# A change to a kernel

A Trainium2 kernel in raw Bass. Each change is traced through the code before it is run; then its result is given, and at the end why.

## The inputs

From the reference program:

~~~python
kernel_name = 'mk_adaln_d1_jaxref_r8_b8add2'
~~~

The reference program's inputs, by name, type and shape:

~~~text
L0_attn_x: float32 [8, 512, 128]
L0_attn_W_in: float32 [256, 128]
L0_attn_conv_w: float32 [128, 3]
L0_attn_W_x: float32 [96, 128]
L0_attn_W_dt: float32 [128, 64]
L0_attn_b_dt: float32 [128]
L0_attn_A_log: float32 [128, 16]
L0_attn_D_param: float32 [128]
L0_attn_W_C: float32 [128, 16]
L0_attn_W_out: float32 [128, 128]
L0_ffn_gate_w: float32 [2, 128]
L0_ffn_w1: float32 [2, 128, 512]
L0_ffn_b1: float32 [2, 512]
L0_ffn_w2: float32 [2, 512, 128]
L0_ffn_b2: float32 [2, 128]
L0_ffn_sw1: float32 [128, 512]
L0_ffn_sb1: float32 [512]
L0_ffn_sw2: float32 [512, 128]
L0_ffn_sb2: float32 [128]
L0_c: float32 [8, 128]
L0_wmod: float32 [128, 768]
~~~

## The kernel

This version passes the check below.

~~~python
from contextlib import ExitStack
import numpy as np
import concourse.bass as bass
from concourse import mybir
FP32 = mybir.dt.float32
ALU = mybir.AluOpType
ACT = mybir.ActivationFunctionType
BATCH, T, D = 8, 512, 128
STATES, RANK, HIDDEN, EXPERTS = 16, 64, 512, 2
NETS = EXPERTS + 1
HCH = HIDDEN // 128
TILES = NETS * HCH
PAIR = 2
GROUPS = STATES // PAIR
ADDS = GROUPS - 1
LN_EPS, DT_EPS, GATE_FLOOR = 1e-5, 1e-5, 0.25
A_RING = 3
BU_RING = 4
S_RING = 4
G_RING = 3
EARLY_TILES = 5
LATE_TILES = TILES - EARLY_TILES
POOL_GROUPS = (0, 3, 6)
DVE_GROUPS = tuple(g for g in range(GROUPS) if g not in POOL_GROUPS)
COLS = {}
_at = 0
for _name, _n in (("conv", 3), ("b_dt", 1), ("a_log", STATES), ("d", 1), ("b1", TILES), ("b2", NETS),
                  ("c", BATCH), ("gate", EXPERTS)):
    COLS[_name] = (_at, _at + _n)
    _at += _n
N_COLS = _at
CHUNKS = T // 128
AHEAD = 2
X_LOADS = [(0, 1), (1, 2), (2, 4), (4, 6), (6, 8)]
XN_BANKS = 3
PE_TAPS = 2
TAPS = 3
DT_RING = 2
def adaln_kernel(nc, x, xT, cols, conv_rows, wsq, wmod, wlow, w1, w2, ident, b_dram, outT):
    ctx = ExitStack()
    with ctx:
        def sb(name, shape, dt=FP32):
            return ctx.enter_context(nc.sbuf_tensor(name, shape, dt))
        def sem(name):
            return ctx.enter_context(nc.semaphore(name))
        cols_sb = sb("cols_sb", [128, N_COLS])
        wsq_sb = sb("wsq_sb", [128, 3 * D + STATES])
        wmod_sb = sb("wmod_sb", [128, 6 * D])
        wlow_sb = sb("wlow_sb", [RANK, 4 * D])
        w1_sb = sb("w1_sb", [128, NETS, HIDDEN])
        w2_sb = sb("w2_sb", [128, NETS, HCH, D])
        ident_sb = sb("ident_sb", [128, 128])
        conv_rep = sb("conv_rep", [128, TAPS, D])
        w_taps = sb("w_taps", [128, TAPS, D])
        cen = sb("cen", [128, 128])
        mean_mat = sb("mean_mat", [128, 128])
        gate_diff = sb("gate_diff", [128, 1])
        gate_rep = sb("gate_rep", [128, 128])
        m_dt = sb("m_dt", [128, D])
        m_c = sb("m_c", [128, D])
        a_pos = sb("a_pos", [128, STATES])
        a_neg = sb("a_neg", [128, STATES])
        b2_sum = sb("b2_sum", [128, 1])
        b2_gb = sb("b2_gb", [128, BATCH])
        c_silu = sb("c_silu", [128, BATCH])
        mod = sb("mod", [128, 6, BATCH])
        g_sign = sb("g_sign", [128, 2, BATCH])
        g_size = sb("g_size", [128, 2, BATCH])
        ones_col = sb("ones_col", [128, 1])
        eps_col = sb("eps_col", [128, 1])
        def col(name, i=0, n=1):
            return cols_sb[:, COLS[name][0] + i:COLS[name][0] + i + n]
        w_xc, w_z, w_out = (wsq_sb[:, k * D:(k + 1) * D] for k in range(3))
        w_b = wsq_sb[:, 3 * D:3 * D + STATES]
        x_res = sb("x_res", [128, BATCH * T])
        xs_all = sb("xs_all", [128, BATCH * T])
        zs_all = sb("zs_all", [128, BATCH * T])
        conv_all, h1_all = xs_all, zs_all
        a_stats = sb("a_stats", [128, BATCH * CHUNKS, 6])
        a_mean = sb("a_mean", [128, BATCH * CHUNKS])
        a_diff = sb("a_diff", [128, BATCH * CHUNKS])
        a_var = sb("a_var", [128, BATCH * CHUNKS])
        a_rstd = sb("a_rstd", [128, BATCH * CHUNKS])
        half_neg = sb("half_neg", [128, BATCH * CHUNKS])
        dt_ring = sb("dt_ring", [128, DT_RING, T])
        dt_log = sb("dt_log", [128, T])
        u_two = sb("u_two", [128, 2, T])
        b_sb = sb("b_sb", [STATES, T])
        b_rep = sb("b_rep", [128, GROUPS, PAIR, T])
        bu_ring = sb("bu_ring", [128, BU_RING, PAIR, T])
        s_ring = sb("s_ring", [128, S_RING, PAIR, T])
        x_tok = s_ring[:].rearrange("p r s t -> p (r s t)").rearrange("p (b c d) -> p b c d", b=BATCH, c=CHUNKS)
        s_acc = sb("s_acc", [128, PAIR, T])
        s_sum = sb("s_sum", [128, T])
        y_sb = sb("y_sb", [128, T])
        x2_two = sb("x2_two", [128, 2, T])
        sq2 = sb("sq2", [128, T])
        rstd_sb = sb("rstd_sb", [128, T])
        x2_norm = sb("x2_norm", [128, T])
        h2 = sb("h2", [128, NETS, T])
        g_ring = sb("g_ring", [128, G_RING, T])
        net_sb = sb("net_sb", [128, T])
        out_sb = sb("out_sb", [128, T])
        bank = ctx.enter_context(nc.psum_tensor("bank", [128, 8, 512], FP32))
        prep = bank[:, 3, :]
        u_ps, var_bank, b_bank = bank[:, 3, :], bank[:, 4, :], bank[0:STATES, 5, :]
        net_out, misc = bank[:, 6, :], bank[:, 7, :]
        ld_cols, ld_wsq, ld_wmod, ld_wlow = sem("ld_cols"), sem("ld_wsq"), sem("ld_wmod"), sem("ld_wlow")
        ld_w1, ld_w2, ld_ident, ld_xT = sem("ld_w1"), sem("ld_w2"), sem("ld_ident"), sem("ld_xT")
        ld_conv, taps_set = sem("ld_conv"), sem("taps_set")
        ld_x = [sem(f"ld_x_{n}") for n in range(len(X_LOADS))]
        cen_set, consts_set, gate_sub, gate_set = sem("cen_set"), sem("consts_set"), sem("gate_sub"), sem("gate_set")
        cond_done, mod_mm, mod_step, mod_done = sem("cond_done"), sem("mod_mm"), sem("mod_step"), sem("mod_done")
        low_mm, low_done, a_exp_done, a_ready = sem("low_mm"), sem("low_done"), sem("a_exp_done"), sem("a_ready")
        stats_done, moments_done, rstd_done = sem("stats_done"), sem("moments_done"), sem("rstd_done")
        xn_done, xnt_mm, h1_done, xc_mm, z_mm = sem("xn_done"), sem("xnt_mm"), sem("h1_done"), sem("xc_mm"), sem("z_mm")
        conv_mid, conv_done, zs_done, xs_done = sem("conv_mid"), sem("conv_done"), sem("zs_done"), sem("xs_done")
        b_mm, b_copied, b_stored, dt_mm = sem("b_mm"), sem("b_copied"), sem("b_stored"), sem("dt_mm")
        b_loaded = [sem(f"b_loaded_{g}") for g in range(GROUPS)]
        dt_abs, dt_relu, dt_exp, dt_ln, dt_done = (sem("dt_abs"), sem("dt_relu"), sem("dt_exp"), sem("dt_ln"),
                                                   sem("dt_done"))
        u_done, u_copied, decay_done, scan_done = sem("u_done"), sem("u_copied"), sem("decay_done"), sem("scan_done")
        bu_dve, bu_pool, added, sum_done = sem("bu_dve"), sem("bu_pool"), sem("added"), sem("sum_done")
        last_added = sem("last_added")
        c_mm, cs_done, y_done, o_mm = sem("c_mm"), sem("cs_done"), sem("y_done"), sem("o_mm")
        attn_done, x2_done, cen2_mm, sq2_done = sem("attn_done"), sem("x2_done"), sem("cen2_mm"), sem("sq2_done")
        var2_mm, ln2_done, rstd2_done = sem("var2_mm"), sem("ln2_done"), sem("rstd2_done")
        xn2_done, h2_done, gate_mm = sem("xn2_done"), sem("h2_done"), sem("gate_mm")
        first_done, second_done = sem("first_done"), sem("second_done")
        hid_mm, hid_done, net_mm, net_scaled = sem("hid_mm"), sem("hid_done"), sem("net_mm"), sem("net_scaled")
        out_done, stored = sem("out_done"), sem("stored")
        LAST = BATCH - 1
        def seq(tile, b):
            return tile[:, b * T:(b + 1) * T]
        def hidden_bank(n):
            return bank[:, 4 + n % 2, :]
        def wait_bu(eng, i, g):
            if g in POOL_GROUPS:
                eng.wait_ge(bu_pool, len(POOL_GROUPS) * i + POOL_GROUPS.index(g) + 1)
            else:
                eng.wait_ge(bu_dve, len(DVE_GROUPS) * i + DVE_GROUPS.index(g) + 1)
        def wait_bu_slot(eng, i, g):
            before = GROUPS * i + g - BU_RING
            if before >= 0:
                eng.wait_ge(scan_done, PAIR * before + PAIR)
        block = ctx.enter_context(nc.Block())
        @block.sync
        def _(sp):
            x_v = x.rearrange("b (c p) d -> p b c d", p=128)
            def load_x(n):
                first, end = X_LOADS[n]
                sp.dma_start(x_tok[:, first:end], x_v[:, first:end]).then_inc(ld_x[n], 16)
            def store_b(p):
                sp.wait_ge(b_copied, p + 1)
                sp.dma_start(b_dram[p], b_sb[:]).then_inc(b_stored, 16)
            def spread_b(p, g):
                if g == 0:
                    sp.wait_ge(b_stored, 16 * (p + 1))
                if p > 0:
                    wait_bu(sp, p - 1, g)
                rows = b_dram[p, PAIR * g:PAIR * g + PAIR, :].partition_broadcast(128)
                sp.dma_start(b_rep[:, g], rows).then_inc(b_loaded[g], 16)
            def store_out(f):
                sp.wait_ge(out_done, f + 1)
                sp.dma_start(outT[:, f * T:(f + 1) * T], out_sb[:]).then_inc(stored, 16)
            load_x(0)
            sp.dma_start(ident_sb[:], ident).then_inc(ld_ident, 16)
            load_x(1)
            sp.dma_start(wsq_sb[:], wsq).then_inc(ld_wsq, 16)
            sp.dma_start(conv_rep[:], conv_rows.partition_broadcast(128)).then_inc(ld_conv, 16)
            load_x(2)
            sp.dma_start(wlow_sb[:], wlow).then_inc(ld_wlow, 16)
            load_x(3)
            load_x(4)
            sp.dma_start(w1_sb[:], w1).then_inc(ld_w1, 16)
            sp.dma_start(w2_sb[:], w2).then_inc(ld_w2, 16)
            sp.dma_start(x_res[:], xT).then_inc(ld_xT, 16)
            store_b(0)
            for g in range(GROUPS):
                spread_b(0, g)
            store_b(1)
            for i in range(BATCH + 2):
                for g in range(GROUPS):
                    if i + 1 < BATCH:
                        spread_b(i + 1, g)
                    if g == 4 and 0 <= i - 2:
                        store_out(i - 2)
                if i + 2 < BATCH:
                    store_b(i + 2)
            sp.wait_ge(stored, 16 * BATCH)
        @block.tensor
        def _(pe):
            def transposes(b):
                pe.wait_ge(xn_done, CHUNKS * (b + 1))
                if b >= XN_BANKS:
                    pe.wait_ge(h1_done, b - XN_BANKS + 1)
                for c in range(CHUNKS):
                    last = nc.tensor.transpose(bank[:, b % XN_BANKS, c * 128:(c + 1) * 128], x_tok[:, b, c], ident_sb[:])
                last.then_inc(xnt_mm, 1)
            def project(b):
                pe.wait_ge(h1_done, b + 1)
                out = bank[:, 4 + b % 2, :]
                if b - 2 >= PE_TAPS:
                    pe.wait_ge(conv_done, 2 * (b - 1 - PE_TAPS))
                elif b >= 2:
                    pe.wait_ge(xs_done, b - 1)
                if b >= PE_TAPS:
                    nc.tensor.matmul(out, w_xc, seq(h1_all, b), start=True, stop=True).then_inc(xc_mm, 1)
                else:
                    if b == 0:
                        pe.wait_ge(taps_set, 1)
                    h1 = seq(h1_all, b)
                    nc.tensor.matmul(out, w_taps[:, 1], h1, start=True, stop=False)
                    nc.tensor.matmul(out[:, 1:T], w_taps[:, 0], h1[:, 0:T - 1], start=False, stop=False)
                    nc.tensor.matmul(out[:, 0:T - 1], w_taps[:, 2], h1[:, 1:T], start=False, stop=True).then_inc(xc_mm, 1)
                if b >= 2:
                    pe.wait_ge(zs_done, b - 1)
                nc.tensor.matmul(bank[:, 6 + b % 2, :], w_z, seq(h1_all, b), start=True, stop=True).then_inc(z_mm, 1)
            pe.wait_ge(ld_wmod, 16)
            pe.wait_ge(cond_done, 1)
            for m in range(6):
                last = nc.tensor.matmul(prep[:, m * BATCH:(m + 1) * BATCH], wmod_sb[:, m * D:(m + 1) * D], c_silu[:],
                                        start=True, stop=True)
            last.then_inc(mod_mm, 1)
            pe.wait_ge(ld_ident, 16)
            for b in range(AHEAD):
                transposes(b)
            pe.wait_ge(ld_wlow, 16)
            nc.tensor.matmul(prep[:, D:2 * D], wlow_sb[:, 0:D], wlow_sb[:, D:2 * D], start=True, stop=True)
            nc.tensor.matmul(prep[:, 2 * D:3 * D], wlow_sb[:, 2 * D:3 * D], wlow_sb[:, 3 * D:4 * D],
                             start=True, stop=True).then_inc(low_mm, 1)
            pe.wait_ge(ld_wsq, 16)
            for b in range(BATCH):
                project(b)
                if b + AHEAD < BATCH:
                    transposes(b + AHEAD)
                if b == 1:
                    pe.wait_ge(mod_step, 1)
                    pe.wait_ge(low_done, 2)
                    pe.wait_ge(xs_done, 1)
                    nc.tensor.matmul(prep[0:STATES], w_b, seq(xs_all, 0), start=True, stop=True).then_inc(b_mm, 1)
                if b == 2:
                    pe.wait_ge(b_copied, 1)
                    nc.tensor.matmul(prep, m_dt[:], seq(xs_all, 0), start=True, stop=True).then_inc(dt_mm, 1)
            pe.wait_ge(ld_w1, 16)
            pe.wait_ge(ld_w2, 16)
            pe.wait_ge(gate_set, 1)
            pe.wait_ge(cen_set, 2)
            pe.wait_ge(conv_done, 2 * (BATCH - PE_TAPS))
            pe.wait_ge(xs_done, BATCH)
            pe.wait_ge(zs_done, BATCH)
            def b_projection(p, f):
                if f >= 0:
                    pe.wait_ge(hid_done, TILES * (f + 1))
                elif p > 1:
                    pe.wait_ge(b_copied, p)
                nc.tensor.matmul(b_bank, w_b, seq(xs_all, p), start=True, stop=True).then_inc(b_mm, 1)
            def dt_projection(p, j):
                if j >= 0:
                    pe.wait_ge(first_done, j + 1)
                elif p > 1:
                    pe.wait_ge(dt_done, p)
                nc.tensor.matmul(misc, m_dt[:], seq(xs_all, p), start=True, stop=True).then_inc(dt_mm, 1)
            def c_projection(j):
                pe.wait_ge(dt_done, min(j + 3, BATCH))
                if j >= 1:
                    pe.wait_ge(first_done, j)
                nc.tensor.matmul(misc, m_c[:], seq(xs_all, j), start=True, stop=True).then_inc(c_mm, 1)
            def out_projection(j):
                pe.wait_ge(y_done, j + 1)
                nc.tensor.matmul(misc, w_out, y_sb[:], start=True, stop=True).then_inc(o_mm, 1)
            def centre2(j):
                pe.wait_ge(x2_done, j + 1)
                nc.tensor.matmul(misc, cen[:], x2_two[:, j % 2], start=True, stop=True).then_inc(cen2_mm, 1)
            def variance2(j):
                pe.wait_ge(sq2_done, j + 1)
                if j > 0:
                    pe.wait_ge(hid_done, TILES * j - 1)
                nc.tensor.matmul(var_bank, mean_mat[:], sq2[:], start=True, stop=True).then_inc(var2_mm, 1)
            def gate(j):
                pe.wait_ge(h2_done, j + 1)
                pe.wait_ge(xn2_done, j + 1)
                nc.tensor.matmul(misc, gate_rep[:], h2[:, 0], start=True, stop=True).then_inc(gate_mm, 1)
            def hidden(b, t):
                n = TILES * b + t
                if t == 0:
                    pe.wait_ge(h2_done, b + 1)
                if t == HCH:
                    pe.wait_ge(first_done, b + 1)
                if t == 2 * HCH:
                    pe.wait_ge(second_done, b + 1)
                if n >= 2:
                    pe.wait_ge(hid_done, n - 1)
                if t == 1:
                    pe.wait_ge(b_copied, min(b + 4, BATCH))
                e, m = divmod(t, HCH)
                nc.tensor.matmul(hidden_bank(n), w1_sb[:, e, m * 128:(m + 1) * 128], h2[:, e],
                                 start=True, stop=True).then_inc(hid_mm, 1)
            def output(b, t):
                n = TILES * b + t
                if t == 0 and b > 0:
                    pe.wait_ge(net_scaled, b)
                pe.wait_ge(hid_done, n + 1)
                e, m = divmod(t, HCH)
                nc.tensor.matmul(net_out, w2_sb[:, e, m], g_ring[:, n % G_RING],
                                 start=(t == 0), stop=(t == TILES - 1)).then_inc(net_mm, 1)
            def expert_tile(b, t):
                hidden(b, t)
                if t:
                    output(b, t - 1)
                if t == TILES - 1:
                    output(b, t)
            for i in range(BATCH + 2):
                j, f = i - 1, i - 2
                mix, rest = 0 <= j < BATCH, 0 <= f
                for s in range(STATES):
                    if i == 0 and s == 1:
                        b_projection(1, f)
                        dt_projection(1, j)
                    if mix and s == 2:
                        c_projection(j)
                    if mix and s == 5:
                        out_projection(j)
                    if mix and s == 7:
                        centre2(j)
                    if mix and s == 8:
                        variance2(j)
                    if i + 2 < BATCH and s == 8:
                        b_projection(i + 2, f)
                    if rest and s < LATE_TILES:
                        expert_tile(f, EARLY_TILES + s)
                    if mix and s == 11:
                        gate(j)
                    if mix and s >= STATES - EARLY_TILES:
                        expert_tile(j, s - (STATES - EARLY_TILES))
                    if i + 2 < BATCH and s == 13:
                        dt_projection(i + 2, j)
        @block.scalar
        def _(act):
            act.dma_start(cols_sb[:], cols).then_inc(ld_cols, 16)
            act.dma_start(wmod_sb[:], wmod).then_inc(ld_wmod, 16)
            act.wait_ge(ld_cols, 16)
            nc.scalar.activation(c_silu[:], col("c", 0, BATCH), ACT.Silu).then_inc(cond_done, 1)
            def modulate(b):
                act.wait_ge(xnt_mm, b + 1)
                nc.scalar.activation(seq(h1_all, b), bank[:, b % XN_BANKS, :], ACT.Identity, bias=mod[:, 0, b:b + 1],
                                     scale=mod[:, 1, b:b + 1]).then_inc(h1_done, 1)
            def middle_tap(b):
                act.wait_ge(xc_mm, b + 1)
                nc.scalar.activation(seq(conv_all, b), bank[:, 4 + b % 2, :], ACT.Copy,
                                     scale=col("conv", 1)).then_inc(conv_mid, 1)
            def silu_z(b):
                act.wait_ge(z_mm, b + 1)
                nc.scalar.activation(seq(zs_all, b), bank[:, 6 + b % 2, :], ACT.Silu).then_inc(zs_done, 1)
            def silu_conv(b):
                act.wait_ge(conv_done, 2 * (b - PE_TAPS) + 2)
                nc.scalar.activation(seq(xs_all, b), seq(conv_all, b), ACT.Silu).then_inc(xs_done, 1)
            def silu_xc(b):
                act.wait_ge(xc_mm, b + 1)
                nc.scalar.activation(seq(xs_all, b), bank[:, 4 + b % 2, :], ACT.Silu).then_inc(xs_done, 1)
            def copy_b(p, projected):
                act.wait_ge(b_mm, p + 1)
                if p > 0:
                    act.wait_ge(b_stored, 16 * p)
                nc.scalar.activation(b_sb[:], projected, ACT.Copy).then_inc(b_copied, 1)
            def dt_absolute(p, projected):
                act.wait_ge(dt_mm, p + 1)
                if p > 0:
                    act.wait_ge(dt_done, p)
                nc.scalar.activation(dt_log[:], projected, ACT.Abs, bias=col("b_dt")).then_inc(dt_abs, 1)
            def dt_exponential(p):
                act.wait_ge(dt_abs, p + 1)
                nc.scalar.activation(dt_log[:], dt_log[:], ACT.Exp, scale=-1.0).then_inc(dt_exp, 1)
            def dt_positive(p, projected):
                act.wait_ge(dt_abs, p + 1)
                nc.scalar.activation(projected, projected, ACT.Relu, bias=col("b_dt")).then_inc(dt_relu, 1)
            def dt_logarithm(p):
                act.wait_ge(dt_exp, p + 1)
                nc.scalar.activation(dt_log[:], dt_log[:], ACT.Ln, bias=ones_col[:]).then_inc(dt_ln, 1)
            def copy_u(p):
                act.wait_ge(u_done, p + 1)
                if p > 0:
                    act.wait_ge(bu_dve, len(DVE_GROUPS) * p)
                nc.scalar.activation(u_ps, u_two[:, p % 2], ACT.Copy).then_inc(u_copied, 1)
            def decay(q):
                i, n = divmod(q, STATES)
                if n == 0:
                    act.wait_ge(dt_done, i + 1)
                if q >= A_RING:
                    act.wait_ge(scan_done, q - A_RING + 1)
                nc.scalar.activation(bank[:, q % A_RING, :], dt_ring[:, i % DT_RING], ACT.Exp,
                                     scale=a_neg[:, n:n + 1]).then_inc(decay_done, 1)
            act.wait_ge(mod_done, 1)
            for b in range(AHEAD):
                modulate(b)
            for b in range(BATCH):
                if b > PE_TAPS:
                    silu_conv(b - 1)
                if b < PE_TAPS:
                    silu_xc(b)
                else:
                    middle_tap(b)
                silu_z(b)
                if b + AHEAD < BATCH:
                    modulate(b + AHEAD)
                if b == 2:
                    copy_b(0, prep[0:STATES])
                if b == 3:
                    dt_absolute(0, prep)
                    dt_positive(0, prep)
                    act.wait_ge(consts_set, 3)
                    nc.scalar.preload_act_table_set("natural_log_exp_and_others")
                    dt_exponential(0)
                    nc.scalar.activation(a_pos[:], col("a_log", 0, STATES), ACT.Exp).then_inc(a_exp_done, 1)
                    dt_logarithm(0)
                    act.wait_ge(a_exp_done, 1)
                    nc.scalar.activation(a_neg[:], a_pos[:], ACT.Copy, scale=-1.0).then_inc(a_ready, 1)
                if b == 6:
                    copy_u(0)
            silu_conv(BATCH - 1)
            nc.scalar.preload_act_table_set("natural_log_exp_and_others")
            act.wait_ge(a_ready, 1)
            decay(0)
            decay(1)
            def square2(j):
                act.wait_ge(cen2_mm, j + 1)
                nc.scalar.activation(sq2[:], misc, ACT.Square).then_inc(sq2_done, 1)
            def rstd2(j):
                act.wait_ge(var2_mm, j + 1)
                nc.scalar.activation(var_bank, var_bank, ACT.Ln, bias=eps_col[:]).then_inc(ln2_done, 1)
                act.wait_ge(ln2_done, j + 1)
                if j > 0:
                    act.wait_ge(xn2_done, j)
                nc.scalar.activation(rstd_sb[:], var_bank, ACT.Exp, scale=-0.5).then_inc(rstd2_done, 1)
            def modulate2(j):
                act.wait_ge(xn2_done, j + 1)
                if j > 0:
                    act.wait_ge(hid_mm, TILES * (j - 1) + HCH)
                    act.wait_ge(first_done, j)
                    act.wait_ge(second_done, j)
                nc.scalar.activation(h2[:, 0], x2_norm[:], ACT.Identity, bias=mod[:, 3, j:j + 1],
                                     scale=mod[:, 4, j:j + 1]).then_inc(h2_done, 1)
            def relu(b, t):
                n = TILES * b + t
                act.wait_ge(hid_mm, n + 1)
                if n >= G_RING:
                    act.wait_ge(net_mm, n - G_RING + 1)
                nc.scalar.activation(g_ring[:, n % G_RING], hidden_bank(n), ACT.Relu,
                                     bias=col("b1", t)).then_inc(hid_done, 1)
            def scale_net(f):
                act.wait_ge(net_mm, TILES * f + TILES)
                if f > 0:
                    act.wait_ge(out_done, f)
                nc.scalar.activation(net_sb[:], net_out, ACT.Identity, bias=b2_gb[:, f:f + 1],
                                     scale=mod[:, 5, f:f + 1]).then_inc(net_scaled, 1)
            for i in range(BATCH + 2):
                j, f = i - 1, i - 2
                mix, rest = 0 <= j < BATCH, 0 <= f
                for s in range(STATES):
                    q = STATES * i + s + A_RING - 1
                    if q < STATES * BATCH:
                        decay(q)
                    if i == 0 and s == 2:
                        copy_b(1, b_bank)
                    if i == 0 and s == 3:
                        dt_absolute(1, misc)
                        dt_exponential(1)
                        dt_positive(1, misc)
                        dt_logarithm(1)
                    if rest and s < LATE_TILES:
                        relu(f, EARLY_TILES + s)
                    if mix and s == 7:
                        square2(j)
                    if rest and s == 7:
                        scale_net(f)
                    if mix and s == 9:
                        rstd2(j)
                    if mix and s == 10:
                        modulate2(j)
                    if mix and s >= STATES - EARLY_TILES:
                        relu(j, s - (STATES - EARLY_TILES))
                    if i + 2 < BATCH and s == 10:
                        copy_b(i + 2, b_bank)
                    if i + 1 < BATCH and s == 12:
                        copy_u(i + 1)
                    if i + 2 < BATCH and s == 14:
                        dt_absolute(i + 2, misc)
                    if i + 2 < BATCH and s == 15:
                        dt_exponential(i + 2)
                        dt_positive(i + 2, misc)
                    if 1 <= i and i + 1 < BATCH and s == 0:
                        dt_logarithm(i + 1)
        @block.vector
        def _(dve):
            nc.vector.memset(ones_col[:], 1.0).then_inc(consts_set, 1)
            nc.vector.memset(eps_col[:], LN_EPS).then_inc(consts_set, 1)
            nc.vector.memset(mean_mat[:], 1.0 / D).then_inc(cen_set, 1)
            nc.vector.memset(half_neg[:], -0.5).then_inc(consts_set, 1)
            dve.wait_ge(ld_ident, 16)
            nc.vector.tensor_scalar(cen[:], ident_sb[:], 1.0 / D, None, ALU.subtract).then_inc(cen_set, 1)
            def statistics(n):
                first, end = X_LOADS[n]
                dve.wait_ge(ld_x[n], 16)
                for b in range(first, end):
                    for c in range(CHUNKS):
                        last = nc.vector.bn_stats(a_stats[:, CHUNKS * b + c], x_tok[:, b, c])
                last.then_inc(stats_done, 1)
                g = slice(CHUNKS * first, CHUNKS * end)
                even, odd = a_stats[:, g, 0:3], a_stats[:, g, 3:6]
                dve.wait_ge(stats_done, n + 1)
                nc.vector.tensor_tensor(a_mean[:, g], even[:, :, 1], odd[:, :, 1], ALU.add)
                nc.vector.tensor_tensor(a_diff[:, g], even[:, :, 1], odd[:, :, 1], ALU.subtract)
                nc.vector.scalar_tensor_tensor(a_var[:, g], even[:, :, 2], D * LN_EPS, odd[:, :, 2],
                                               ALU.add, ALU.add).then_inc(moments_done, 1)
                dve.wait_ge(moments_done, 3 * n + 1)
                nc.vector.tensor_scalar(a_mean[:, g], a_mean[:, g], 0.5, None, ALU.mult)
                nc.vector.scalar_tensor_tensor(a_diff[:, g], a_diff[:, g], 0.25, a_diff[:, g],
                                               ALU.mult, ALU.mult).then_inc(moments_done, 1)
                dve.wait_ge(moments_done, 3 * n + 2)
                nc.vector.scalar_tensor_tensor(a_var[:, g], a_var[:, g], 1.0 / D, a_diff[:, g],
                                               ALU.mult, ALU.add).then_inc(moments_done, 1)
            def normalise(b):
                for n, (first, end) in enumerate(X_LOADS):
                    if first <= b < end:
                        dve.wait_ge(rstd_done, n + 1)
                for c in range(CHUNKS):
                    at = CHUNKS * b + c
                    nc.vector.tensor_scalar(x_tok[:, b, c], x_tok[:, b, c], a_mean[:, at:at + 1],
                                            a_rstd[:, at:at + 1], ALU.subtract, ALU.mult).then_inc(xn_done, 1)
            def convolve(b):
                xc, out = bank[:, 4 + b % 2, :], seq(conv_all, b)
                dve.wait_ge(conv_mid, b - PE_TAPS + 1)
                nc.vector.scalar_tensor_tensor(out[:, 1:T], xc[:, 0:T - 1], col("conv", 0), out[:, 1:T],
                                               ALU.mult, ALU.add).then_inc(conv_done, 1)
                dve.wait_ge(conv_done, 2 * (b - PE_TAPS) + 1)
                nc.vector.scalar_tensor_tensor(out[:, 0:T - 1], xc[:, 1:T], col("conv", 2), out[:, 0:T - 1],
                                               ALU.mult, ALU.add).then_inc(conv_done, 1)
            def modulation():
                dve.wait_ge(mod_mm, 1)
                dve.wait_ge(ld_cols, 16)
                mps = prep[:, 0:6 * BATCH].rearrange("p (m b) -> p m b", b=BATCH)
                nc.vector.tensor_copy(mod[:], mps).then_inc(mod_step, 1)
                nc.vector.tensor_tensor(b2_sum[:], col("b2", 0), col("b2", 1), ALU.add).then_inc(mod_step, 1)
                dve.wait_ge(mod_step, 2)
                gates, scales = mod[:, 2:6:3], mod[:, 1:5:3]
                nc.vector.tensor_scalar(scales, scales, 1.0, None, ALU.add).then_inc(mod_step, 1)
                nc.vector.tensor_scalar(g_sign[:], gates, 0.0, 2.0, ALU.is_ge, ALU.mult).then_inc(mod_step, 1)
                nc.vector.tensor_scalar(g_size[:], gates, -1.0, GATE_FLOOR, ALU.mult, ALU.max).then_inc(mod_step, 1)
                nc.vector.tensor_tensor(b2_sum[:], b2_sum[:], col("b2", 2), ALU.add).then_inc(mod_step, 1)
                dve.wait_ge(mod_step, 6)
                nc.vector.tensor_tensor(g_size[:], gates, g_size[:], ALU.max).then_inc(mod_step, 1)
                dve.wait_ge(mod_step, 7)
                nc.vector.scalar_tensor_tensor(gates, g_sign[:], -1.0, g_size[:], ALU.add, ALU.mult).then_inc(mod_step, 1)
                dve.wait_ge(mod_step, 8)
                nc.vector.tensor_scalar(b2_gb[:], mod[:, 5], b2_sum[:], None, ALU.mult).then_inc(mod_done, 1)
            def low_products():
                dve.wait_ge(low_mm, 1)
                nc.vector.tensor_copy(m_dt[:], prep[:, D:2 * D]).then_inc(low_done, 1)
                nc.vector.tensor_copy(m_c[:], prep[:, 2 * D:3 * D]).then_inc(low_done, 1)
                nc.vector.tensor_tensor(gate_diff[:], col("gate", 0), col("gate", 1), ALU.subtract).then_inc(gate_sub, 1)
                dve.wait_ge(gate_sub, 1)
                nc.vector.tensor_copy(gate_rep[:], gate_diff[:].to_broadcast([128, 128])).then_inc(gate_set, 1)
            def dt_sum(p, projected):
                dve.wait_ge(dt_ln, p + 1)
                dve.wait_ge(dt_relu, p + 1)
                if p >= DT_RING:
                    dve.wait_ge(decay_done, STATES * (p - DT_RING + 1))
                    dve.wait_ge(u_done, p - DT_RING + 1)
                nc.vector.scalar_tensor_tensor(dt_ring[:, p % DT_RING], dt_log[:], DT_EPS, projected,
                                               ALU.add, ALU.add).then_inc(dt_done, 1)
            statistics(0)
            modulation()
            statistics(1)
            normalise(0)
            statistics(2)
            normalise(1)
            low_products()
            normalise(2)
            normalise(3)
            statistics(3)
            normalise(4)
            normalise(5)
            statistics(4)
            normalise(6)
            for b in range(PE_TAPS, BATCH):
                convolve(b)
                if b == PE_TAPS:
                    normalise(7)
                    dt_sum(0, prep)
            def multiply(i, g):
                dve.wait_ge(u_copied, i + 1)
                dve.wait_ge(b_loaded[g], 16 * (i + 1))
                wait_bu_slot(dve, i, g)
                nc.vector.tensor_tensor(bu_ring[:, (GROUPS * i + g) % BU_RING], b_rep[:, g],
                                        u_ps.unsqueeze(1).to_broadcast([128, PAIR, T]), ALU.mult).then_inc(bu_dve, 1)
            def scan(i, n):
                q, g = STATES * i + n, n // PAIR
                group = GROUPS * i + g
                if n % PAIR == 0:
                    wait_bu(dve, i, g)
                    if group >= S_RING:
                        b, k = divmod(group - S_RING, GROUPS)
                        dve.wait_ge(added, ADDS * b + max(k, 1))
                dve.wait_ge(decay_done, q + 1)
                nc.vector.tensor_tensor_scan(s_ring[:, group % S_RING, n % PAIR], bank[:, q % A_RING, :],
                                             bu_ring[:, group % BU_RING, n % PAIR], 0.0,
                                             ALU.mult, ALU.add).then_inc(scan_done, 1)
            def last_sum():
                i, g = LAST, GROUPS - 1
                dve.wait_ge(scan_done, STATES * BATCH)
                dve.wait_ge(added, ADDS * i + g - 1)
                nc.vector.tensor_tensor(s_acc[:], s_acc[:], s_ring[:, (GROUPS * i + g) % S_RING],
                                        ALU.add).then_inc(last_added, 1)
                dve.wait_ge(last_added, 1)
                nc.vector.tensor_tensor(s_sum[:], s_acc[:, 0], s_acc[:, 1], ALU.add).then_inc(sum_done, 1)
            def combine(j):
                dve.wait_ge(c_mm, j + 1)
                dve.wait_ge(sum_done, j + 1)
                nc.vector.tensor_tensor(misc, misc, s_sum[:], ALU.mult).then_inc(cs_done, 1)
                dve.wait_ge(cs_done, j + 1)
                nc.vector.scalar_tensor_tensor(y_sb[:], seq(xs_all, j), col("d"), misc,
                                               ALU.mult, ALU.add).then_inc(y_done, 1)
            def residual1(j):
                dve.wait_ge(o_mm, j + 1)
                nc.vector.scalar_tensor_tensor(misc, misc, mod[:, 2, j:j + 1], seq(zs_all, j),
                                               ALU.mult, ALU.mult).then_inc(attn_done, 1)
                dve.wait_ge(attn_done, j + 1)
                if j >= 2:
                    dve.wait_ge(out_done, j - 1)
                if j == 0:
                    dve.wait_ge(ld_xT, 16)
                nc.vector.tensor_tensor(x2_two[:, j % 2], misc, seq(x_res, j), ALU.add).then_inc(x2_done, 1)
            def normalise2(j):
                dve.wait_ge(rstd2_done, j + 1)
                if j > 0:
                    dve.wait_ge(h2_done, j)
                nc.vector.tensor_tensor(x2_norm[:], misc, rstd_sb[:], ALU.mult).then_inc(xn2_done, 1)
            def mask_first(j):
                dve.wait_ge(gate_mm, j + 1)
                dve.wait_ge(h2_done, j + 1)
                if j > 0:
                    dve.wait_ge(hid_mm, TILES * (j - 1) + 2 * HCH)
                    dve.wait_ge(second_done, j)
                nc.vector.scalar_tensor_tensor(h2[:, 1], misc, 0.0, h2[:, 0], ALU.is_ge, ALU.mult).then_inc(first_done, 1)
            def last_second():
                dve.wait_ge(first_done, BATCH)
                dve.wait_ge(hid_mm, TILES * LAST)
                nc.vector.tensor_tensor(h2[:, 2], h2[:, 0], h2[:, 1], ALU.subtract).then_inc(second_done, 1)
            def last_residual():
                dve.wait_ge(net_scaled, BATCH)
                dve.wait_ge(stored, 16 * LAST)
                nc.vector.tensor_tensor(out_sb[:], net_sb[:], x2_two[:, LAST % 2], ALU.add).then_inc(out_done, 1)
            for i in range(BATCH + 2):
                j, f = i - 1, i - 2
                mix, scanning = 0 <= j < BATCH, i < BATCH
                for s in range(STATES):
                    if scanning and s == 0:
                        multiply(i, 1)
                    if scanning and s == 2:
                        multiply(i, 2)
                    if scanning and s == 5:
                        multiply(i, 4)
                    if scanning and s == 8:
                        multiply(i, 5)
                    if scanning and s == 10:
                        multiply(i, 7)
                    if scanning:
                        scan(i, s)
                    if i + 1 < BATCH and s == (5 if i == 0 else 2):
                        dt_sum(i + 1, misc)
                    if i == BATCH and s == 0:
                        last_sum()
                    if mix and s == 4:
                        combine(j)
                    if mix and s == 6:
                        residual1(j)
                    if mix and s == 10:
                        normalise2(j)
                    if mix and s == 12:
                        mask_first(j)
                        if j == LAST:
                            last_second()
            last_residual()
        @block.gpsimd
        def _(pool):
            def first_rstd(n):
                first, end = X_LOADS[n]
                g = slice(CHUNKS * first, CHUNKS * end)
                pool.wait_ge(moments_done, 3 * n + 3)
                nc.gpsimd.tensor_tensor(a_rstd[:, g], a_var[:, g], half_neg[:, g], ALU.pow).then_inc(rstd_done, 1)
            def multiply(i, g):
                pool.wait_ge(u_done, i + 1)
                pool.wait_ge(b_loaded[g], 16 * (i + 1))
                wait_bu_slot(pool, i, g)
                nc.gpsimd.tensor_tensor(bu_ring[:, (GROUPS * i + g) % BU_RING], b_rep[:, g],
                                        u_two[:, i % 2].unsqueeze(1).to_broadcast([128, PAIR, T]),
                                        ALU.mult).then_inc(bu_pool, 1)
            def make_u(p):
                pool.wait_ge(dt_done, p + 1)
                if p >= 2:
                    pool.wait_ge(u_copied, p - 1)
                    pool.wait_ge(bu_pool, len(POOL_GROUPS) * (p - 1))
                nc.gpsimd.tensor_tensor(u_two[:, p % 2], dt_ring[:, p % DT_RING], seq(xs_all, p), ALU.mult).then_inc(u_done, 1)
            def add(i, g):
                pool.wait_ge(scan_done, STATES * i + PAIR * g + PAIR)
                if g == 1:
                    if i > 0:
                        pool.wait_ge(sum_done, i)
                    first = s_ring[:, (GROUPS * i) % S_RING]
                else:
                    pool.wait_ge(added, ADDS * i + g - 1)
                    first = s_acc[:]
                nc.gpsimd.tensor_tensor(s_acc[:], first, s_ring[:, (GROUPS * i + g) % S_RING], ALU.add).then_inc(added, 1)
            def sum_pair(i):
                pool.wait_ge(added, ADDS * i + ADDS)
                if i > 0:
                    pool.wait_ge(cs_done, i)
                nc.gpsimd.tensor_tensor(s_sum[:], s_acc[:, 0], s_acc[:, 1], ALU.add).then_inc(sum_done, 1)
            def residual2(f):
                pool.wait_ge(net_scaled, f + 1)
                if f > 0:
                    pool.wait_ge(stored, 16 * f)
                nc.gpsimd.tensor_tensor(out_sb[:], net_sb[:], x2_two[:, f % 2], ALU.add).then_inc(out_done, 1)
            def mask_second(j):
                pool.wait_ge(first_done, j + 1)
                if j > 0:
                    pool.wait_ge(hid_mm, TILES * j)
                nc.gpsimd.tensor_tensor(h2[:, 2], h2[:, 0], h2[:, 1], ALU.subtract).then_inc(second_done, 1)
            pool.wait_ge(consts_set, 3)
            for n in range(len(X_LOADS)):
                first_rstd(n)
                if n == 0:
                    pool.wait_ge(ld_conv, 16)
                    pool.wait_ge(ld_wsq, 16)
                    nc.gpsimd.tensor_tensor(w_taps[:], conv_rep[:], w_xc.unsqueeze(1).to_broadcast([128, TAPS, D]),
                                            ALU.mult).then_inc(taps_set, 1)
            pool.wait_ge(xs_done, 1)
            make_u(0)
            multiply(0, 0)
            for i in range(BATCH + 1):
                j, f = i - 1, i - 2
                scanning = i < BATCH
                for s in range(STATES):
                    if s == 0 and scanning and i > 0:
                        add(i - 1, GROUPS - 1)
                        sum_pair(i - 1)
                    if scanning and s == 1:
                        multiply(i, 3)
                    if s == (9 if i == 0 else 3) and i + 1 < BATCH:
                        make_u(i + 1)
                    if scanning and s in (4, 6, 8, 10, 12, 14):
                        add(i, s // 2 - 1)
                    if scanning and s == 7:
                        multiply(i, 6)
                    if 0 <= f < LAST and s == 9:
                        residual2(f)
                    if i + 1 < BATCH and s == 11:
                        multiply(i + 1, 0)
                    if 0 <= j < LAST and s == 14:
                        mask_second(j)
def kernel(**inputs):
    import concourse.bacc as bacc
    from concourse.bass_utils import run_bass_kernel_spmd
    g = {k: np.asarray(v) for k, v in inputs.items()}
    def put(a):
        return np.ascontiguousarray(a)
    x = g["L0_attn_x"]
    w_x = g["L0_attn_W_x"]
    w_c_pad = np.zeros((RANK, 2 * D), np.float32)
    w_c_pad[:STATES, :D] = w_x[RANK + STATES:]
    w_c_pad[:STATES, D:] = g["L0_attn_W_C"].T
    w1 = np.stack([g["L0_ffn_sw1"], *g["L0_ffn_w1"]], 1)
    w2 = np.stack([g["L0_ffn_sw2"], *g["L0_ffn_w2"]], 0)
    b1 = np.stack([g["L0_ffn_sb1"], *g["L0_ffn_b1"]], 0)
    b2 = np.stack([g["L0_ffn_sb2"], *g["L0_ffn_b2"]], 0)
    arrays = {
        "x": x,
        "xT": x.reshape(BATCH * T, D).T,
        "cols": np.concatenate([g["L0_attn_conv_w"], g["L0_attn_b_dt"][:, None], g["L0_attn_A_log"],
                                g["L0_attn_D_param"][:, None], b1.reshape(TILES, 128).T, b2.T, g["L0_c"].T,
                                g["L0_ffn_gate_w"].T], 1),
        "conv_rows": g["L0_attn_conv_w"].T,
        "wsq": np.concatenate([g["L0_attn_W_in"].T, g["L0_attn_W_out"].T, w_x[RANK:RANK + STATES].T], 1),
        "wmod": g["L0_wmod"],
        "wlow": np.concatenate([w_x[:RANK], g["L0_attn_W_dt"].T, w_c_pad], 1),
        "w1": w1,
        "w2": w2.reshape(NETS, HCH, 128, D).transpose(2, 0, 1, 3),
        "ident": np.eye(128, dtype=np.float32),
    }
    nc = bacc.Bacc("TRN2", target_bir_lowering=False, num_devices=1)
    arrays = {f"in_{k}": put(v) for k, v in arrays.items()}
    aps = [nc.dram_tensor(k, v.shape, mybir.dt.from_np(v.dtype), kind="ExternalInput").ap() for k, v in arrays.items()]
    b_dram = nc.dram_tensor("b_dram", (BATCH, STATES, T), FP32).ap()
    outT = nc.dram_tensor("outT", (D, BATCH * T), FP32, kind="ExternalOutput").ap()
    adaln_kernel(nc, *aps, b_dram, outT)
    r = run_bass_kernel_spmd(nc, [arrays], core_ids=[0])
    return put(r.results[0]["outT"].reshape(D, BATCH, T).transpose(1, 2, 0))
~~~

## The check

Each version is built for the chip and then run in the instruction-level simulator with its race detector on. The run must end, and the outputs must be finite and agree with the reference within bounds. A version can fail by a data race, a semaphore race, a deadlock, NaN or inf, wrong values, a read of memory that it has not written, or a refusal by the build. The simulator fills memory that was never written with NaN and refuses most reads of bytes that still belong to an earlier tile.

## Change 1, to the kernel above

~~~diff
--- before.py
+++ after.py
@@ -14,7 +14,7 @@
 GROUPS = STATES // PAIR
 ADDS = GROUPS - 1
 LN_EPS, DT_EPS, GATE_FLOOR = 1e-5, 1e-5, 0.25
-A_RING = 3
+A_RING = 4
 BU_RING = 4
 S_RING = 4
 G_RING = 3
@@ -103,7 +103,7 @@
         out_sb = sb("out_sb", [128, T])
         bank = ctx.enter_context(nc.psum_tensor("bank", [128, 8, 512], FP32))
         prep = bank[:, 3, :]
-        u_ps, var_bank, b_bank = bank[:, 3, :], bank[:, 4, :], bank[0:STATES, 5, :]
+        var_bank, b_bank = bank[:, 4, :], bank[0:STATES, 5, :]
         net_out, misc = bank[:, 6, :], bank[:, 7, :]
         ld_cols, ld_wsq, ld_wmod, ld_wlow = sem("ld_cols"), sem("ld_wsq"), sem("ld_wmod"), sem("ld_wlow")
         ld_w1, ld_w2, ld_ident, ld_xT = sem("ld_w1"), sem("ld_w2"), sem("ld_ident"), sem("ld_xT")
@@ -119,7 +119,7 @@
         b_loaded = [sem(f"b_loaded_{g}") for g in range(GROUPS)]
         dt_abs, dt_relu, dt_exp, dt_ln, dt_done = (sem("dt_abs"), sem("dt_relu"), sem("dt_exp"), sem("dt_ln"),
                                                    sem("dt_done"))
-        u_done, u_copied, decay_done, scan_done = sem("u_done"), sem("u_copied"), sem("decay_done"), sem("scan_done")
+        u_done, decay_done, scan_done = sem("u_done"), sem("decay_done"), sem("scan_done")
         bu_dve, bu_pool, added, sum_done = sem("bu_dve"), sem("bu_pool"), sem("added"), sem("sum_done")
         last_added = sem("last_added")
         c_mm, cs_done, y_done, o_mm = sem("c_mm"), sem("cs_done"), sem("y_done"), sem("o_mm")
@@ -377,11 +377,6 @@
             def dt_logarithm(p):
                 act.wait_ge(dt_exp, p + 1)
                 nc.scalar.activation(dt_log[:], dt_log[:], ACT.Ln, bias=ones_col[:]).then_inc(dt_ln, 1)
-            def copy_u(p):
-                act.wait_ge(u_done, p + 1)
-                if p > 0:
-                    act.wait_ge(bu_dve, len(DVE_GROUPS) * p)
-                nc.scalar.activation(u_ps, u_two[:, p % 2], ACT.Copy).then_inc(u_copied, 1)
             def decay(q):
                 i, n = divmod(q, STATES)
                 if n == 0:
@@ -415,13 +410,11 @@
                     dt_logarithm(0)
                     act.wait_ge(a_exp_done, 1)
                     nc.scalar.activation(a_neg[:], a_pos[:], ACT.Copy, scale=-1.0).then_inc(a_ready, 1)
-                if b == 6:
-                    copy_u(0)
             silu_conv(BATCH - 1)
             nc.scalar.preload_act_table_set("natural_log_exp_and_others")
             act.wait_ge(a_ready, 1)
-            decay(0)
-            decay(1)
+            for q in range(A_RING - 1):
+                decay(q)
             def square2(j):
                 act.wait_ge(cen2_mm, j + 1)
                 nc.scalar.activation(sq2[:], misc, ACT.Square).then_inc(sq2_done, 1)
@@ -481,8 +474,6 @@
                         relu(j, s - (STATES - EARLY_TILES))
                     if i + 2 < BATCH and s == 10:
                         copy_b(i + 2, b_bank)
-                    if i + 1 < BATCH and s == 12:
-                        copy_u(i + 1)
                     if i + 2 < BATCH and s == 14:
                         dt_absolute(i + 2, misc)
                     if i + 2 < BATCH and s == 15:
@@ -588,11 +579,12 @@
                     normalise(7)
                     dt_sum(0, prep)
             def multiply(i, g):
-                dve.wait_ge(u_copied, i + 1)
+                dve.wait_ge(u_done, i + 1)
                 dve.wait_ge(b_loaded[g], 16 * (i + 1))
                 wait_bu_slot(dve, i, g)
                 nc.vector.tensor_tensor(bu_ring[:, (GROUPS * i + g) % BU_RING], b_rep[:, g],
-                                        u_ps.unsqueeze(1).to_broadcast([128, PAIR, T]), ALU.mult).then_inc(bu_dve, 1)
+                                        u_two[:, i % 2].unsqueeze(1).to_broadcast([128, PAIR, T]),
+                                        ALU.mult).then_inc(bu_dve, 1)
             def scan(i, n):
                 q, g = STATES * i + n, n // PAIR
                 group = GROUPS * i + g
@@ -698,7 +690,7 @@
             def make_u(p):
                 pool.wait_ge(dt_done, p + 1)
                 if p >= 2:
-                    pool.wait_ge(u_copied, p - 1)
+                    pool.wait_ge(bu_dve, len(DVE_GROUPS) * (p - 1))
                     pool.wait_ge(bu_pool, len(POOL_GROUPS) * (p - 1))
                 nc.gpsimd.tensor_tensor(u_two[:, p % 2], dt_ring[:, p % DT_RING], seq(xs_all, p), ALU.mult).then_inc(u_done, 1)
             def add(i, g):
~~~

### Trace

1. The diff, hunk by hunk.
   - `A_RING` goes from 3 to 4, so decays and scans use `bank[:, q % 4, :]`, PSUM banks 0 to 3.
   - `u_ps` (bank 3) is dropped. `prep` stays on bank 3.
   - Semaphore `u_copied` is dropped.
   - `copy_u` is removed, with its waits on `u_done` and `bu_dve`.
   - The calls `copy_u(0)` and `copy_u(i + 1)` go. The prologue issues `decay(0)`, `decay(1)` and `decay(2)`.
   - Vector `multiply` waits on `u_done` and reads `u_two[:, i % 2]` in SBUF.
   - `make_u(p)` for p >= 2 waits on `bu_dve` >= 5(p-1) in place of `u_copied` >= p-1.

2. Names. The printed uses of `u_copied` were the declaration, `copy_u`, `multiply` and `make_u`; all are changed. `u_ps` was used in `copy_u` and `multiply` only. `bu_dve` exists and is incremented once per Vector `multiply`. `DVE_GROUPS` is (1, 2, 4, 5, 7), five per batch, and the Vector loop calls exactly those groups. No dangling name remains.

3. Does bank 3 still hold live data when a decay first writes it? The first such write is `decay(3)`, at i=0, s=0, since q = 0 + 0 + 3. Bank 3 carries, in order, the modulation matmuls, the low-rank products, the B projection and the dt projection of batch 0.
   - The last reader is `dt_sum(0, prep)` on the Vector engine, which increments `dt_done` to 1.
   - ACT runs `act.wait_ge(dt_done, i + 1)` in `decay(0)`, value 1, before `decay(3)`.
   - Earlier readers are covered: PE waited for `mod_step` 1 and `low_done` 2 before the B matmul, and for `b_copied` 1 before the dt matmul.
   - `dt_positive(0, prep)` wrote there on ACT, and `dt_sum` waited for `dt_relu` 1, so that write completed too.

   The bank is free at `decay(3)`.

4. Does anything in the main loop use bank 3 besides the ring? `var_bank` is 4, `b_bank` is 5, hidden tiles use `4 + n % 2`, `net_out` is 6 and `misc` is 7. `prep` appears only in the prologue. No other user remains.

5. `decay(2)` now sits before the loop. Bank 2 held the transposes of batches 2 and 5; `modulate(5)` read it after `xnt_mm` 6 and incremented `h1_done`. PE waited on `h1_done` 6 for `project(5)`, and later ACT waits on its products stand before `decay(2)`. Banks 0 and 1 held batches 6 and 7, and are entered by the same two decays as before. `silu_conv(7)` waits for the last convolution, which needs `conv_mid` and `xc_mm` for batch 7, itself after `h1_done` 8. The transposes are all finished.

6. Ring recurrence. For q >= 4, `act.wait_ge(scan_done, q - A_RING + 1)`: q=4 waits for 1, the scan of q=0 in bank 0. A middle q=67 waits for 64, scan 63, bank 3. The last q=127 waits for 124, scan 123, bank 3. Each is the previous reader of that bank. The scan waits `decay_done` q+1 and indexes with the same `A_RING`. While scan q reads, outstanding decays reach q+3 at most, in the other three banks, so the bank × quadrant collision described in the Trainium skill on PSUM does not arise.

7. Does the deeper lead deadlock? At step s, ACT issues q = 16i+s+3, which needs `scan_done` 16i+s, the same count as before (q-2 with q = 16i+s+2). The first decay of batch i+1 moves from s=14 to s=13 and waits `dt_done` i+2.
   - For i=0, `dt_sum(1)` is at Vector step 5 and its ACT inputs are at s=3.
   - For i=3, `dt_sum(4)` is at Vector step 2, its logarithm at ACT step 0, its Relu at s=15 of i=2.
   - For i=6, `dt_sum(7)` is likewise early; at i=7, q stops at 127.

   No wait points forward. The dt slot: `dt_sum(p)` waits `decay_done` 16(p-1), covering every decay of batch p-2, all issued by ACT in iteration p-2 at s=12. Consistent.

8. Who writes `u_two` before the Vector read? `multiply(i, g)` waits `u_done` i+1, incremented by `make_u(i)` on slot i%2. For i=0 that is value 1 and slot 0; for i=7, value 8 and slot 1. This reads completed data.

9. Can Pool overwrite `u_two` under a Vector read? `make_u(2)` writes slot 0 after `bu_dve` 5 and `bu_pool` 3, all eight products of batch 0. `make_u(4)` waits 15 and 9, batches 0 to 2. `make_u(7)` waits 30 and 18, batches 0 to 5, so batch 5 in slot 1 is covered. `make_u(1)` writes the untouched slot 1. ACT no longer reads `u_two`, so losing `u_copied` loses no reader.

10. Does the new Pool wait form a cycle? `make_u(i+1)` at Pool step 3 of iteration i waits `bu_dve` 5i, reached at Vector step 10 of iteration i-1. That multiply needs slot (i-1, 3), whose scans are at s=6 and 7, and `multiply(i-1, 3)` was issued by Pool at s=1. `multiply(i-1, 6)` is at Pool step 7. All precede. Vector iteration i then needs `u_done` i+1 from Pool iteration i-1 (s=3, or s=9 for batch 1), which waits `dt_done` i+1 from Vector iteration i-1. It also precedes.

11. The removed waits were also transitive orders. Vector once learned through `u_copied` that ACT had finished its prologue up to b=6. The exposed buffer is `s_ring`, which shares bytes with `x_tok`. Scans write it only after `decay_done` 1, which follows `modulate(7)` and its `xnt_mm` 8, so every PE transpose has read `x_tok`. The early `multiply(0, 1)` writes `bu_ring`, which aliases nothing. `dt_log` is guarded by `dt_done` p; `misc` by `dt_done`, `first_done` and `gate_mm` chains; `dt_ring` reuse by its own `u_done` wait. ACT's lost wait on `bu_dve` guarded only `u_ps`.

12. Legality. `multiply` now has two SBUF tensor inputs, both starting at partition 0, so the different-quadrant hang stated in the Trainium skill on VectorE does not apply. Port contention with Pool costs time only. The broadcast expression is the one Pool already uses, shape [128, 2, 512]. SBUF is unchanged; all FP32. Table sets: the removed Copy needs none, and decays follow the preload.

13. Weighing. The riskiest new access is `decay(3)` on bank 3, closed by `act.wait_ge(dt_done, i + 1)` in `decay(0)`. Next is the direct Vector read of `u_two`, closed by `pool.wait_ge(bu_dve, len(DVE_GROUPS) * (p - 1))`. Arithmetic values are unchanged. The forecast is a pass.

Verdict before the run: it passes the check (chance of passing: 95 in 100).

### Result

The version passed the check. It also gave the right result on a Trainium2 chip.

## Why change 1 passed

A near version deadlocked:

~~~text
DeadlockException: Deadlock detected!
simulate(): machine quiescent with 34 timeline(s) still parked — deadlock:
  Core 0: DVE is stuck at I-2585 (TensorScalarPtr, kernel.py:597): decay_done (Sem157) is 127 and must be >= 128. Everything found on this core that adds to it has run; ACT I-1627 (Activation, kernel.py:386) is the last in program order.
  Core 0: PL is stuck at I-2976 (EventSemaphore, just before kernel.py:715): net_scaled (Sem183) is 6 and must be >= 7. ACT I-1665 (Activation, kernel.py:447) would add 1, but comes 6 instructions after I-1656, where ACT is stuck; 1 more instruction 
~~~

From that version to this one:

~~~diff
--- before.py
+++ after.py
@@ -414,6 +414,6 @@
             nc.scalar.preload_act_table_set("natural_log_exp_and_others")
             act.wait_ge(a_ready, 1)
-            decay(0)
-            decay(1)
+            for q in range(A_RING - 1):
+                decay(q)
             def square2(j):
                 act.wait_ge(cen2_mm, j + 1)
~~~

The easiest thing to break when `A_RING` becomes 4 is the start of the decay ring. The loop issues `q = STATES * i + s + A_RING - 1`, so its first decay is now 3. The prologue must issue exactly 0, 1 and 2, and `for q in range(A_RING - 1): decay(q)` does so. The loop's 125 decays (3 to 127) plus 3 give 128, the total that the last scan waits for.

The near version kept `decay(0)` and `decay(1)`, so `decay(2)` was never issued and the total was 127. The message says this: DVE is stuck because "decay_done (Sem157) is 127 and must be >= 128", and everything that adds to it has run. Pool's missing `net_scaled` follows downstream: `residual2(6)` needs the seventh `scale_net`, which lies behind the point where ACT is stuck. By the code, `scan(2)` there could also start on the increment of `decay(3)` while bank 2 had no decay of its own; the run did not report that.

The deciding rule comes from the code: the prologue must supply every index below the loop's first. The other new access, Vector's read of `u_two`, is kept by `dve.wait_ge(u_done, i + 1)` and by Pool's wait on `bu_dve`.

The trace in hindsight. The forecast was right. Steps 3 and 5 decided it: `decay(2)` stands before the loop and `decay(3)` is the loop's first. No step adds up the 128 decays, though step 6 recounts the ring waits correctly.

Step 7 is false in "all issued by ACT in iteration p-2 at s=12". Only the last decay of batch p-2 is issued at s=12; its first three come in iteration p-3 at s=13, 14 and 15 (for batch 0, in the prologue), the rest at s=0 to 12. The conclusion stands, since all precede.

The passing run settles the doubts of steps 7 and 10 about a cycle. The chip gave the right result too. No step rests on left-out lines.

To carry over. When a ring's depth also sets how far a producer loop runs ahead, check that the prologue issues every index below the loop's first, and that the total of increments equals the last wait's value.
